# Attention stage of the fused block: the look-ahead high part moves from the vector to the scalar engine, and per-step work is reordered on the DMA, tensor, scalar and vector queues

A Trainium2 kernel in raw Bass, reviewed for correctness before it was run.

## The reference

~~~python
import numpy as np
import jax
import jax.numpy as jnp
def _softmax(x, axis=-1):
    return jax.nn.softmax(x, axis=axis)
def _gelu(x):
    return jax.nn.gelu(x, approximate=True)
def _silu(x):
    return jax.nn.silu(x)
def _sigmoid(x):
    return jax.nn.sigmoid(x)
def _layernorm(x, axis=-1, eps=1e-05):
    m = jnp.mean(x, axis=axis, keepdims=True)
    v = jnp.var(x, axis=axis, keepdims=True)
    return (x - m) / jnp.sqrt(v + eps)
def _scatter_add(tgt, idx, src, axis=0):
    return tgt.at[idx].add(src)
def _segment_sum(src, seg, n):
    return jax.ops.segment_sum(src, seg, n)
kernel_name = 'mk_prb_d1_jaxref_r4_65ac6d'
def setup_inputs(seed: int=0):
    np.random.seed(seed)
    _w = jnp.asarray
    def _L0_attn_setup():
        import jax, jax.numpy as jnp
        import numpy as np
        HEADS = 8
        DIM_HEAD = 64
        SCALE = DIM_HEAD ** (-0.5)
        key = jax.random.key(seed)
        k1, k2, k3 = jax.random.split(key, 3)
        B, N, D = (2, 512, 256)
        dim_inner = HEADS * DIM_HEAD
        x = jax.random.normal(k1, (B, N, D), dtype=jnp.float32)
        W_qkv = jax.random.normal(k2, (6 * dim_inner, D), dtype=jnp.float32) * 0.02
        W_out = jax.random.normal(k3, (D, dim_inner), dtype=jnp.float32) * 0.02
        return {'x': x, 'W_qkv': W_qkv, 'W_out': W_out}
    _L0_attn_in = _L0_attn_setup()
    def _L0_ffn_setup():
        import jax, jax.numpy as jnp
        import numpy as np
        DIM = 256
        HIDDEN = 768
        SCALE = 1.0 / 127.0
        def _dequant(w_int, dtype):
            return w_int.astype(dtype) * jnp.asarray(SCALE, dtype)
        key = jax.random.key(seed)
        k_x, k_g, k_u, k_d = jax.random.split(key, 4)
        x = jax.random.normal(k_x, (4, 512, DIM), dtype=jnp.float32)
        w_gate = jax.random.randint(k_g, (HIDDEN, DIM), -127, 128, dtype=jnp.int32)
        w_up = jax.random.randint(k_u, (HIDDEN, DIM), -127, 128, dtype=jnp.int32)
        w_down = jax.random.randint(k_d, (DIM, HIDDEN), -127, 128, dtype=jnp.int32)
        return {'x': x, 'w_gate': w_gate, 'w_up': w_up, 'w_down': w_down}
    _L0_ffn_in = _L0_ffn_setup()
    _d = {'L0_attn_x': _L0_attn_in['x'], 'L0_attn_W_qkv': _L0_attn_in['W_qkv'], 'L0_attn_W_out': _L0_attn_in['W_out'], 'L0_ffn_w_gate': _L0_ffn_in['w_gate'], 'L0_ffn_w_up': _L0_ffn_in['w_up'], 'L0_ffn_w_down': _L0_ffn_in['w_down']}
    _x0 = _d['L0_attn_x']
    _d['L0_attn_x'] = jax.random.normal(jax.random.fold_in(jax.random.key(seed), 1), (8, 512, 256), dtype=_x0.dtype)
    del _x0
    return _d
def reference(L0_attn_x, L0_attn_W_qkv, L0_attn_W_out, L0_ffn_w_gate, L0_ffn_w_up, L0_ffn_w_down):
    def _L0_attn_ref(x, W_qkv, W_out):
        import jax, jax.numpy as jnp
        import numpy as np
        HEADS = 8
        DIM_HEAD = 64
        SCALE = DIM_HEAD ** (-0.5)
        B, N, D = x.shape
        h, d = (HEADS, DIM_HEAD)
        qkvs = x @ W_qkv.T
        qkvs = qkvs.reshape(B, N, 6, h, d)
        qkvs = jnp.transpose(qkvs, (2, 0, 3, 1, 4))
        qu, ku, vu, qc, kc, vc = qkvs
        qu_s = qu * SCALE
        qc_s = qc * SCALE
        neg = -jnp.finfo(x.dtype).max
        causal_mask = jnp.triu(jnp.ones((N, N), dtype=bool), 1)
        term1 = jnp.einsum('bhid,bhjd->bhij', qc_s, vu)
        term1 = jnp.where(causal_mask, 0.0, term1)
        lookahead = jax.nn.sigmoid(jnp.einsum('bhid,bhjd->bhij', qu_s, ku))
        lookahead = jnp.where(causal_mask, lookahead, 0.0)
        Su = jnp.einsum('bhij,bhkj->bhik', term1, lookahead)
        Sc = jnp.einsum('bhid,bhjd->bhij', qc_s, kc)
        scores = Sc - jax.nn.silu(Su)
        scores = jnp.where(causal_mask, neg, scores)
        attn = jax.nn.softmax(scores, axis=-1)
        out = jnp.einsum('bhij,bhjd->bhid', attn, vc)
        out = jnp.transpose(out, (0, 2, 1, 3)).reshape(B, N, h * d)
        return out @ W_out.T
    def _L0_ffn_ref(x, w_gate, w_up, w_down):
        import jax, jax.numpy as jnp
        import numpy as np
        DIM = 256
        HIDDEN = 768
        SCALE = 1.0 / 127.0
        def _dequant(w_int, dtype):
            return w_int.astype(dtype) * jnp.asarray(SCALE, dtype)
        wg = _dequant(w_gate, x.dtype)
        wu = _dequant(w_up, x.dtype)
        wd = _dequant(w_down, x.dtype)
        gate = jnp.einsum('bsd,hd->bsh', x, wg)
        up = jnp.einsum('bsd,hd->bsh', x, wu)
        h = jax.nn.silu(gate) * up
        return jnp.einsum('bsh,dh->bsd', h, wd)
    x = L0_attn_x
    xn = _layernorm(x, axis=-1)
    x = x + _L0_attn_ref(xn, L0_attn_W_qkv, L0_attn_W_out) + _L0_ffn_ref(xn, L0_ffn_w_gate, L0_ffn_w_up, L0_ffn_w_down)
    return x
_drawn_inputs = setup_inputs
def setup_inputs(seed=0):
    import zlib
    import numpy as np
    out = dict(_drawn_inputs(seed))
    spreads = {}
    factors = {'L0_attn_W_qkv': 58.509, 'L0_attn_W_out': 57.19}
    for name, (base, spread) in spreads.items():
        noise = np.random.default_rng([zlib.crc32(name.encode()), seed]).standard_normal(out[name].shape)
        drawn = base * np.exp(spread * noise) if base else spread * noise
        out[name] = jnp.asarray(drawn.astype(out[name].dtype))
    for name, factor in factors.items():
        out[name] = (out[name] * factor).astype(out[name].dtype)
    return out
~~~

## The kernel before

This version passed the check below.

Parts that the change does not touch are left out, as marked.

~~~python
import numpy as np
import concourse.bass as bass
from concourse import mybir
from contextlib import ExitStack
F32 = mybir.dt.float32
F32R = mybir.dt.float32r
BF16 = mybir.dt.bfloat16
I32 = mybir.dt.int32
ALU = mybir.AluOpType
ACT = mybir.ActivationFunctionType
P = 128
BATCH, SEQ, DIM = 8, 512, 256
HEADS, DH = 8, 64
INNER = HEADS * DH
HIDDEN = 768
KD = DIM // P
TT = SEQ // P
PAIRS = HEADS // 2
EPS = 1e-5
QU, KU, VU, QC, KC, VC = range(6)
TRI = 1280
GROUP = [(0, 512), (512, 512), (1024, 256)]
WIDE = {4: 0, 3: 512, 1: 896, 2: 1024}
ROWS = [(4,), (3, 1), (2,)]
HIGH, LOW = 0, 1
PRODUCTS = [(HIGH, HIGH), (HIGH, LOW), (LOW, HIGH)]
LOOK_SCALE = 1.0 / 16
SU_SCALE = 1.0 / 32
KC_FACTOR = -4.0
MASKED = 2.0 ** 100
NO_SCORE = 3.0e38
def split_weights(nc, W_qkv, W_high, W_low):
# ... lines 33 to 36 left out
    with ctx:
        raw = ctx.enter_context(nc.sbuf_tensor("w_raw", [P, tiles, DIM], F32))
        ident = ctx.enter_context(nc.sbuf_tensor("w_ident", [P, P], F32))
        banks = [ctx.enter_context(nc.psum_tensor(f"w_bank{i}", [P, 512], F32)) for i in range(4)]
        loaded = [ctx.enter_context(nc.semaphore(f"w_loaded{i}")) for i in range(6)]
        zeroed = ctx.enter_context(nc.semaphore("w_zeroed"))
        ident_ready = ctx.enter_context(nc.semaphore("w_ident_ready"))
        turned = ctx.enter_context(nc.semaphore("w_turned"))
        high_done = ctx.enter_context(nc.semaphore("w_high_done"))
        low_done = ctx.enter_context(nc.semaphore("w_low_done"))
# ... lines 47 to 73 left out
        def _(act):
            for n in range(groups):
                t, k = divmod(n, KD)
                act.wait_ge(turned, n + 1)
                act.activation(W_high[:, k, t * INNER:(t + 1) * INNER], banks[n % 4][:, :], ACT.Copy,
                               scale=KC_FACTOR if t == KC else 1.0).then_inc(high_done, 1)
        @block.vector
        def _(dve):
# ... lines 82 to 88 left out
X_BANKS = 3
PROJ_ORDER = [QC, KC, QU, KU, VU]
FIRST, MIDDLE, LAST = range(3)
# ... lines 92 to 134 left out
X_PLAN = x_schedule()
def attention(nc, x, W_high, W_low, heads_out):
    ctx = ExitStack()
    with ctx:
        def sb(name, shape, dt):
            return ctx.enter_context(nc.sbuf_tensor(name, shape, dt))
        def pb(name):
            return ctx.enter_context(nc.psum_tensor(name, [P, 512], F32))
        def sem(name):
            return ctx.enter_context(nc.semaphore(name))
# ... lines 145 to 170 left out
        X = [pb(f"X{i}") for i in range(X_BANKS)]
        Su = [pb(f"Su{i}") for i in range(2)]
        Sc = [pb(f"Sc{i}") for i in range(2)]
        O = pb("O")
# ... lines 175 to 192 left out
        tanh_done = sem("tanh_done")
        tanh_masked = sem("tanh_masked")
        L_high = sem("L_high")
        L_ready = sem("L_ready")
        T_high = sem("T_high")
        T_low = sem("T_low")
        T_ready = sem("T_ready")
        scores_filled = sem("scores_filled")
        gate_done = sem("gate_done")
        silu_done = sem("silu_done")
# ... lines 203 to 212 left out
        def x_use(part, b, key):
# ... lines 214 to 217 left out
            n0, n1 = X_PLAN[FIRST][1][bank], X_PLAN[MIDDLE][1][bank]
            return bank, (b - 1) * n1 + n0 + nth if part == MIDDLE else (BATCH - 2) * n1 + n0 + nth
        def wait_before(eng, signal, value):
            eng.wait_ge(signal, value)
            eng.sem_inc(ticks, 1)
        def after(n, per, j):
            return n * per + j + 1
        def proj_count(q, t):
            return q * 5 + PROJ_ORDER.index(t) + 1
        def x_read(b, key):
            kind, s, n = key
            if kind == "XT":
                return xT_low, after(0 if s == "first" else b + 1, KD, n)
            if kind == "L":
                return tanh_done, after(b * HEADS + s, 3, n)
            if kind == "T":
                return T_low, after(b * HEADS + s, 3, n)
            if kind == "PT":
                return PT_low, after(b * HEADS + s - 2, 3, n)
            if kind == "V":
                return v_low, after(b, 4, 2 * (s // 4) + n)
            return proj_low, proj_count(b * PAIRS + (0 if s < 0 else s // 2 + 1), n)
        block = ctx.enter_context(nc.Block())
        def batches(eng, program):
            program(0, FIRST)
            with eng.Fori(1, BATCH - 1) as b:
                program(b, MIDDLE)
            program(BATCH - 1, LAST)
        def steps(part):
            return range(HEADS + (2 if part == LAST else 0))
        @block.sync
        def _(sp):
            def load_x(b):
                sp.dma_start(xb[:, :, :], x[bass.ds(b * SEQ, SEQ), :].rearrange("(n p) d -> p n d", p=P)) \
                  .then_inc(x_loaded, 16)
            def program(b, part):
                for s in steps(part):
                    g = b * HEADS + s
                    if s == 0 and part != LAST:
                        sp.wait_ge(xT_low, b * KD + KD)
                        sp.sem_inc(ticks, 1)
                        load_x(b + 1)
                    if s >= 2 or part != FIRST:
                        if s % 2 == 1:
                            par = ((s - 3) // 2) % 2
                            sp.wait_ge(o_copied, g - 1)
                            sp.sem_inc(ticks, 1)
                            sp.dma_start(heads_out[bass.ds((b * PAIRS + (s - 3) // 2) * P, P), :],
                                         o_s[:, par, :]).then_inc(o_stored[par], 16)
                    if s < HEADS and (s < 6 or part != LAST):
                        q = b * PAIRS + s // 2 + 1
                        if s % 2 == 0:
                            dup(QC, q, (s // 2 + 1) % 2)
                        else:
                            dup(QU, q, 0)
                if part == LAST:
                    sp.wait_ge(o_stored[0], 16 * BATCH * PAIRS // 2)
                    sp.wait_ge(o_stored[1], 16 * BATCH * PAIRS // 2)
            def dup(t, q, par):
                sp.wait_ge(proj_low, proj_count(q, t))
                sp.sem_inc(ticks, 1)
                tile, done = (qc_s[:, par], qc_twice) if t == QC else (qu_s[:, :], qu_twice)
                words = tile.bitcast(F32)
                sp.dma_start(words[DH:P, 0, :, :], words[0:DH, 0, :, :]).then_inc(done, 16)
                sp.dma_start(words[0:DH, 1, :, :], words[DH:P, 1, :, :]).then_inc(done, 16)
            load_x(0)
            dup(QC, 0, 0)
            dup(QU, 0, 0)
            batches(sp, program)
        @block.gpsimd
        def _(pool):
            pool.memset(ident[:, :], 0.0).then_inc(zeroed, 1)
            pool.memset(ident16[:, :], 0.0).then_inc(zeroed, 1)
# ... lines 291 to 302 left out
            def mask_tanh(g, j):
                wait_before(pool, tanh_done, after(g, 3, j))
                first, n = [(WIDE[4] + 384, 1), (WIDE[3] + 256, 2), (WIDE[2] + 128, 1)][j]
                v = tanh_l[:, first:first + n * P].rearrange("p (n c) -> p n c", n=n)
                pool.affine_select(out=v, in_=v, compare_op=ALU.is_ge, fill=-1.0, base=-1,
                                   pattern=[[0, n], [-1, P]], channel_multiplier=1).then_inc(tanh_masked, 1)
            def mask_T(g, par, j):
                wait_before(pool, T_low, after(g, 3, j))
                for i, w in enumerate(ROWS[j]):
                    v = T_s[:, par, :, WIDE[w]:WIDE[w] + P]
# ... lines 313 to 315 left out
            def norm(g, s, j):
                hp = s % 2
                wait_before(pool, inv_done, after(g, 3, j))
                for w in ROWS[j]:
                    v = prob[:, hp, WIDE[w]:WIDE[w] + w * P]
                    last = pool.tensor_scalar(v, v, inv[:, hp, w - 1:w], None, ALU.mult)
                last.then_inc(prob_ready, 1)
            def program(b, part):
                for s in steps(part)[0:HEADS + 1]:
                    g = b * HEADS + s
                    if s < HEADS:
                        for j in range(3):
                            mask_tanh(g, j)
                        for j in range(3):
                            mask_T(g, s % 2, j)
                    if s >= 1 or part != FIRST:
                        for j in range(3):
                            norm(g - 1, (s - 1) % HEADS, j)
                    if s == 4 and part != LAST:
                        rstd_of(b + 1)
            rstd_of(0)
            batches(pool, program)
        @block.tensor
        def _(pe):
# ... lines 340 to 352 left out
            def project(part, b, s, t, p):
# ... lines 354 to 356 left out
                for k in range(KD):
                    for a, c in PRODUCTS:
                        W = (W_high, W_low)[a]
# ... lines 360 to 363 left out
            def values(part, b, s, n):
                bank, filled = into_x(part, b, ("V", s, n))
                cols = slice(VC * INNER + (s // 4) * 2 * P, VC * INNER + (s // 4 + 1) * 2 * P)
                for i in range(2):
                    tok = slice((2 * n + i) * P, (2 * n + i + 1) * P)
                    m = 0
                    for k in range(KD):
                        for a, c in PRODUCTS:
                            W = (W_high, W_low)[c]
# ... lines 373 to 376 left out
            def look_ahead(part, b, s):
                for j in range(3):
                    bank, filled = into_x(part, b, ("L", s, j))
                    for w in ROWS[j]:
                        J, at = w - 1, WIDE[w] - GROUP[j][0]
                        for a in (HIGH, LOW):
                            last = pe.matmul(bank[:, at:at + w * P], ku_s[:, s % 2, J * P:(J + 1) * P],
                                             qu_s[:, s % 2, a, 0:w * P], start=(a == 0), stop=(a == 1))
                    last.then_inc(filled, 1)
            def term1(part, b, s):
                par = (s // 2) % 2
                for j in range(3):
                    bank, filled = into_x(part, b, ("T", s, j))
                    for w in ROWS[j]:
                        J, at = TT - w, WIDE[w] - GROUP[j][0]
                        for a in (HIGH, LOW):
                            last = pe.matmul(bank[:, at:at + w * P], vu_s[:, s % 2, J * P:(J + 1) * P],
                                             qc_s[:, par, s % 2, a, J * P:SEQ], start=(a == 0), stop=(a == 1))
                    last.then_inc(filled, 1)
            def scores(g, s, j):
                hp, par, slot = s % 2, (s // 2) % 2, (s + j) % 2
                if not (isinstance(g, int) and 3 * g + j < 2):
                    pe.wait_ge(scores_emptied, 3 * g + j - 1)
                for w in ROWS[j]:
                    I, at = w - 1, WIDE[w] - GROUP[j][0]
                    for a in (HIGH, LOW):
                        pe.matmul(Sc[slot][:, at:at + w * P], qc_s[:, par, hp, a, I * P:(I + 1) * P],
                                  kc_s[:, par, hp, 0:w * P], start=(a == 0), stop=False)
                    pe.matmul(Sc[slot][:, at + I * P:at + w * P], ident16[:, :], mask16[:, :],
                              start=False, stop=True)
                if j == 0:
                    pe.wait_ge(T_ready, after(g, 3, 2))
                    pe.wait_ge(L_ready, after(g, 3, 2))
                for w in ROWS[j]:
                    I, at = w - 1, WIDE[w] - GROUP[j][0]
                    for J in range(I, -1, -1):
                        to = WIDE[TT - J] + (I - J) * P
                        for n, (a, c) in enumerate(PRODUCTS):
                            last = pe.matmul(Su[slot][:, at:at + (J + 1) * P], T_s[:, hp, a, to:to + P],
                                             L_s[:, hp, c, WIDE[J + 1]:WIDE[J + 1] + (J + 1) * P],
                                             start=(J == I and n == 0), stop=(J == 0 and n == 2))
                last.then_inc(scores_filled, 1)
            def turn_probs(part, b, s, g):
                hp = s % 2
                pe.wait_ge(prob_ready, after(g, 3, 2))
                for j in range(3):
                    bank, filled = into_x(part, b, ("PT", s, j))
                    for w in ROWS[j]:
                        K, at = TT - w, WIDE[w] - GROUP[j][0]
                        for I in range(K, TT):
                            last = pe.transpose(bank[:, at + (I - K) * P:at + (I - K + 1) * P],
# ... lines 428 to 430 left out
            def attend(s, g):
                slot = (s - 2) % HEADS
                if not (isinstance(g, int) and g == 0):
                    pe.wait_ge(o_copied, g)
                pe.wait_ge(PT_low, after(g, 3, 2))
                cols = slice((slot // 2 % 2) * P, (slot // 2 % 2 + 1) * P)
                for K in range(TT):
# ... lines 438 to 441 left out
                                         start=(K == 0 and n == 0), stop=(K == TT - 1 and n == 2))
                last.then_inc(o_filled, 1)
            def program(b, part):
                for s in steps(part):
                    g = b * HEADS + s
                    back1 = (s >= 1 or part != FIRST) and s <= HEADS
                    back2 = s >= 2 or part != FIRST
                    q = b * PAIRS + s // 2
                    ahead = s < HEADS and (s < 6 or part != LAST)
                    if back1:
                        scores(g - 1, (s - 1) % HEADS, 0)
                    if s < HEADS:
                        if s % 2 == 0:
                            pe.wait_ge(proj_low, proj_count(q, VU))
                            pe.wait_ge(qu_twice, (q + 1) * 32)
                            pe.wait_ge(qc_twice, (q + 1) * 32)
                        look_ahead(part, b, s)
                        term1(part, b, s)
                        if s == 6 and part != LAST:
                            transpose_x(part, b, s, b + 1)
                    if back1:
                        scores(g - 1, (s - 1) % HEADS, 1)
                    if s % 2 == 1 and ahead:
                        project(part, b, s, QU, (s // 2 + 1) % PAIRS)
                    if back2:
                        turn_probs(part, b, s, g - 2)
                    if back1:
                        scores(g - 1, (s - 1) % HEADS, 2)
                    if ahead:
                        if s == 6:
                            pe.wait_ge(xT_low, (b + 1) * KD + KD)
                        for t in ((KU, VU) if s % 2 else (QC, KC)):
                            project(part, b, s, t, (s // 2 + 1) % PAIRS)
                    if s < HEADS and s % 4 == 0:
                        for n in range(2):
                            values(part, b, s, n)
                    if back2:
                        if (s - 2) % 4 == 0 and s >= 0:
                            pe.wait_ge(v_low, 4 * b + 2 * ((s - 2) // 4) + 2)
                        attend(s, g - 2)
            pe.wait_ge(consts, 4)
# ... lines 483 to 488 left out
        def _(act):
# ... lines 490 to 493 left out
            def high_xT(part, b, s):
                for k in range(KD):
                    bank = from_x(part, b, ("XT", s, k))
                    act.activation(xT[:, HIGH, k, :], bank[:, :], ACT.Copy).then_inc(xT_high, 1)
            def high_proj(part, b, s, t, par):
                bank = from_x(part, b, ("proj", s, t))
                for h in range(2):
                    rows = slice(h * DH, (h + 1) * DH)
                    dst = {KU: ku_s[rows, h, :], VU: vu_s[rows, h, :], KC: kc_s[rows, par, h, :],
                           QU: qu_s[rows, h, HIGH, :], QC: qc_s[rows, par, h, HIGH, :]}[t]
                    last = act.activation(dst, bank[rows, :], ACT.Copy)
                last.then_inc(proj_high, 1)
            def high_values(part, b, s, n):
                bank = from_x(part, b, ("V", s, n))
                act.activation(v_s[:, s // 4, HIGH, 2 * n:2 * n + 2, :], bank[:, :].rearrange("p (n c) -> p n c", n=2),
                               ACT.Copy).then_inc(v_high, 1)
            def tanh_of_L(part, b, s, g, j):
                bank = from_x(part, b, ("L", s, j))
                c, n = GROUP[j]
                if not (isinstance(g, int) and g == 0):
                    act.wait_ge(L_ready, after(g - 1, 3, j))
                act.activation(tanh_l[:, c:c + n], bank[:, 0:n], ACT.Tanh, scale=LOOK_SCALE).then_inc(tanh_done, 1)
            def high_T(part, b, s, g, j):
                bank = from_x(part, b, ("T", s, j))
                c, n = GROUP[j]
                if not (isinstance(g, int) and g < 2):
                    act.wait_ge(scores_filled, after(g - 2, 3, 2))
                act.activation(T_s[:, s % 2, HIGH, c:c + n], bank[:, 0:n], ACT.Copy).then_inc(T_high, 1)
            def gate_of(g, s, j):
                c, n = GROUP[j]
                if not (isinstance(g, int) and g == 0):
                    act.wait_ge(scores_emptied, after(g - 1, 3, j))
                act.wait_ge(scores_filled, after(g, 3, j))
                act.activation(gate[:, c:c + n], Su[(s + j) % 2][:, 0:n], ACT.Tanh, scale=SU_SCALE) \
                   .then_inc(gate_done, 1)
            def exp_of(g, s, j):
                hp = s % 2
                act.wait_ge(scores_emptied, after(g, 3, j))
                for w in ROWS[j]:
                    v = prob[:, hp, WIDE[w]:WIDE[w] + w * P]
                    last = act.activation(v, v, ACT.Exp, bias=least[:, hp, w - 1:w], scale=-1.0,
                                          accum_out=total[:, hp, w - 1:w])
                last.then_inc(exp_done, 1)
            def high_PT(part, b, s, g, j):
                bank = from_x(part, b, ("PT", s, j))
                c, n = GROUP[j]
                if not (isinstance(g, int) and g == 0):
                    act.wait_ge(o_filled, g)
                act.activation(PT_s[:, HIGH, c:c + n], bank[:, 0:n], ACT.Copy).then_inc(PT_high, 1)
            def copy_o(b, s, g):
                slot = (s - 2) % HEADS
                rows, par = slice((slot % 2) * DH, (slot % 2 + 1) * DH), (slot // 2) % 2
                act.wait_ge(o_filled, g + 1)
                if slot % 2 == 0 and not (isinstance(b, int) and b * PAIRS + (s - 2) // 2 < 2):
                    act.wait_ge(o_stored[par], ((b * PAIRS + (s - 2) // 2 - par) // 2) * 16
                                if isinstance(b, int) else (b * (PAIRS // 2) + ((s - 2) // 2 - par) // 2) * 16)
                act.activation(o_s[rows, par, :], O[rows, :], ACT.Copy).then_inc(o_copied, 1)
            def program(b, part):
                for s in steps(part):
                    g = b * HEADS + s
                    back1 = (s >= 1 or part != FIRST) and s <= HEADS
                    back2 = s >= 2 or part != FIRST
                    ahead = s < HEADS and (s < 6 or part != LAST)
                    par = (s // 2 + 1) % 2
                    s1 = (s - 1) % HEADS
                    if back1:
                        gate_of(g - 1, s1, 0)
                    if s < HEADS:
                        for j in range(3):
                            tanh_of_L(part, b, s, g, j)
                        for j in range(3):
                            high_T(part, b, s, g, j)
                    if back1:
                        exp_of(g - 1, s1, 0)
                    if s == 6 and part != LAST:
                        high_xT(part, b, s)
                    if back1:
                        gate_of(g - 1, s1, 1)
                    if s % 2 == 1 and ahead:
                        high_proj(part, b, s, QU, par)
                    if back2:
                        for j in range(3):
                            high_PT(part, b, s, g - 2, j)
                    if back1:
                        exp_of(g - 1, s1, 1)
                        gate_of(g - 1, s1, 2)
                    if ahead:
                        for t in ((KU, VU) if s % 2 else (QC, KC)):
                            high_proj(part, b, s, t, par)
                    if s < HEADS and s % 4 == 0:
                        for n in range(2):
                            high_values(part, b, s, n)
                    if back1:
                        exp_of(g - 1, s1, 2)
                    if back2:
                        copy_o(b, s, g - 2)
# ... lines 590 to 594 left out
        def _(dve):
            def x_bank(part, key):
                return X[X_PLAN[part][0][key][0]]
            def low_xT(part, b, s, nb):
                for k in range(KD):
                    bank = x_bank(part, ("XT", s, k))
                    dve.wait_ge(xT_high, nb * KD + k + 1)
                    dve.tensor_tensor(xT[:, LOW, k, :], bank[:, :], xT[:, HIGH, k, :].bitcast(F32), ALU.subtract) \
                       .then_inc(xT_low, 1)
            def low_proj(part, b, s, t, par, q):
                bank = x_bank(part, ("proj", s, t))
                dve.wait_ge(proj_high, proj_count(q, t))
                for h in range(2):
                    rows, other = slice(h * DH, (h + 1) * DH), slice((1 - h) * DH, (2 - h) * DH)
                    high, out = {KU: (ku_s[rows, h, :], ku_s[other, h, :]),
                                 VU: (vu_s[rows, h, :], vu_s[other, h, :]),
                                 KC: (kc_s[rows, par, h, :], kc_s[other, par, h, :]),
                                 QU: (qu_s[rows, h, HIGH, :], qu_s[rows, h, LOW, :]),
                                 QC: (qc_s[rows, par, h, HIGH, :], qc_s[rows, par, h, LOW, :])}[t]
                    last = dve.tensor_tensor(out, bank[rows, :], high.bitcast(F32), ALU.subtract)
                last.then_inc(proj_low, 1)
            def low_values(part, b, s, n):
                bank = x_bank(part, ("V", s, n))
                dve.wait_ge(v_high, 4 * b + 2 * (s // 4) + n + 1)
                dve.tensor_tensor(v_s[:, s // 4, LOW, 2 * n:2 * n + 2, :],
                                  bank[:, :].rearrange("p (n c) -> p n c", n=2),
                                  v_s[:, s // 4, HIGH, 2 * n:2 * n + 2, :].bitcast(F32), ALU.subtract) \
                   .then_inc(v_low, 1)
            def high_L(g, s, j):
                c, n = GROUP[j]
                dve.wait_ge(tanh_masked, after(g, 3, j))
                if not (isinstance(g, int) and g < 2):
                    dve.wait_ge(scores_filled, after(g - 2, 3, 2))
                dve.tensor_scalar(L_s[:, s % 2, HIGH, c:c + n], tanh_l[:, c:c + n], 1.0, None, ALU.add) \
                   .then_inc(L_high, 1)
            def low_L(g, s, j):
                c, n = GROUP[j]
                dve.wait_ge(L_high, after(g, 3, j))
                dve.scalar_tensor_tensor(L_s[:, s % 2, LOW, c:c + n], tanh_l[:, c:c + n], 1.0,
                                         L_s[:, s % 2, HIGH, c:c + n].bitcast(F32), ALU.add, ALU.subtract) \
                   .then_inc(L_ready, 1)
            def low_T(part, b, s, g, j):
                bank = x_bank(part, ("T", s, j))
                c, n = GROUP[j]
                dve.wait_ge(T_high, after(g, 3, j))
                dve.tensor_tensor(T_s[:, s % 2, LOW, c:c + n], bank[:, 0:n],
                                  T_s[:, s % 2, HIGH, c:c + n].bitcast(F32), ALU.subtract) \
                   .then_inc(T_low, 1)
            def silu_of(g, s, j):
                c, n = GROUP[j]
                dve.wait_ge(gate_done, after(g, 3, j))
                dve.scalar_tensor_tensor(gate[:, c:c + n], gate[:, c:c + n], 1.0, Su[(s + j) % 2][:, 0:n],
                                         ALU.add, ALU.mult).then_inc(silu_done, 1)
            def minus_scores(g, s, j):
                hp = s % 2
                wait_before(dve, silu_done, after(g, 3, j))
                if j == 0 and not (isinstance(g, int) and g < 2):
                    wait_before(dve, PT_high, after(g - 2, 3, 2))
                for w in ROWS[j]:
                    at = WIDE[w] - GROUP[j][0]
                    last = dve.tensor_tensor_reduce(prob[:, hp, WIDE[w]:WIDE[w] + w * P],
                                                    Sc[(s + j) % 2][:, at:at + w * P],
                                                    gate[:, WIDE[w]:WIDE[w] + w * P], SU_SCALE, NO_SCORE,
                                                    ALU.add, ALU.min, least[:, hp, w - 1:w])
                last.then_inc(scores_emptied, 1)
            def inverse(g, s, j):
                hp = s % 2
                for i, w in enumerate(ROWS[j]):
                    if i == 0:
                        dve.wait_ge(exp_done, after(g, 3, j))
                    last = dve.reciprocal(inv[:, hp, w - 1:w], total[:, hp, w - 1:w])
                last.then_inc(inv_done, 1)
            def low_PT(part, b, s, g, j):
                bank = x_bank(part, ("PT", s, j))
                c, n = GROUP[j]
                dve.wait_ge(PT_high, after(g, 3, j))
                dve.tensor_tensor(PT_s[:, LOW, c:c + n], bank[:, 0:n],
                                  PT_s[:, HIGH, c:c + n].bitcast(F32), ALU.subtract) \
                   .then_inc(PT_low, 1)
            def x_stats(nb):
# ... lines 675 to 683 left out
                dve.wait_ge(agg_done, nb + 1)
                dve.tensor_scalar(var_eps[:, :], mean_var[:, :, 1], EPS, None, ALU.add).then_inc(var_done, 1)
            def x_norm(nb):
                for n in range(TT):
                    if n == 0:
                        dve.wait_ge(rstd_done, nb + 1)
                    last = dve.tensor_scalar(xb[:, n, :], xb[:, n, :], mean_var[:, n, 0:1], rstd[:, n:n + 1],
                                             ALU.subtract, ALU.mult)
                last.then_inc(xn_done, 1)
            def program(b, part):
                for s in steps(part):
                    g = b * HEADS + s
                    back1 = (s >= 1 or part != FIRST) and s <= HEADS
                    back2 = s >= 2 or part != FIRST
                    ahead = s < HEADS and (s < 6 or part != LAST)
                    par, q = (s // 2 + 1) % 2, b * PAIRS + s // 2 + 1
                    s1 = (s - 1) % HEADS
                    if back1:
                        silu_of(g - 1, s1, 0)
                    for j in range(3 if s < HEADS else 1):
                        if s < HEADS:
                            high_L(g, s, j)
                        if j == 0 and back1:
                            minus_scores(g - 1, s1, 0)
                        if s < HEADS:
                            low_L(g, s, j)
                    if s < HEADS:
                        for j in range(3):
                            low_T(part, b, s, g, j)
                    if s == 6 and part != LAST:
                        low_xT(part, b, s, b + 1)
                    if back1:
                        silu_of(g - 1, s1, 1)
                        inverse(g - 1, s1, 0)
                        minus_scores(g - 1, s1, 1)
                    if s % 2 == 1 and ahead:
                        low_proj(part, b, s, QU, par, q)
                    if back2:
                        low_PT(part, b, s, g - 2, 0)
                        low_PT(part, b, s, g - 2, 1)
                    if back1:
                        silu_of(g - 1, s1, 2)
                    if back2:
                        low_PT(part, b, s, g - 2, 2)
                    if back1:
                        minus_scores(g - 1, s1, 2)
                        inverse(g - 1, s1, 1)
                    if ahead:
                        for t in ((KU, VU) if s % 2 else (QC, KC)):
                            low_proj(part, b, s, t, par, q)
                    if s < HEADS and s % 4 == 0:
                        for n in range(2):
                            low_values(part, b, s, n)
                    if back1:
                        inverse(g - 1, s1, 2)
                    if s == 3 and part != LAST:
                        x_stats(b + 1)
                    if s == 5 and part != LAST:
                        x_norm(b + 1)
            x_stats(0)
            x_norm(0)
            low_xT(FIRST, 0, "first", 0)
            for t in PROJ_ORDER:
                low_proj(FIRST, 0, -1, t, 0, 0)
            batches(dve, program)
def ffn_and_sum(nc, x, w_gate, w_up, w_down, W_out, heads_out, out):
    HT = HIDDEN // P
    OT = INNER // P
    ctx = ExitStack()
    with ctx:
        def sb(name, shape, dt):
            return ctx.enter_context(nc.sbuf_tensor(name, shape, dt))
        def sem(name):
            return ctx.enter_context(nc.semaphore(name))
# ... lines 758 to 782 left out
        def pb(name):
            return ctx.enter_context(nc.psum_tensor(name, [P, 512], F32))
        G = [pb(f"f_G{i}") for i in range(2)]
        U = [pb(f"f_U{i}") for i in range(2)]
        Y = [pb(f"f_Y{i}") for i in range(2)]
        XT = [pb(f"f_XT{i}") for i in range(2)]
# ... lines 789 to 948 left out
        def _(act):
            for n, (which, blocks, high, _, factor) in enumerate(weight_groups):
                act.wait_ge(w_turned, n + 1)
                act.activation(high, shaped(bank_of(n, blocks), high), ACT.Copy, scale=factor).then_inc(w_high, 1)
            def high_xT(b):
                for k in range(KD):
                    act.wait_ge(xT_filled, b * KD + k + 1)
                    act.activation(xT[:, HIGH, k, :], XT[k][:, :], ACT.Copy).then_inc(xT_high, 1)
            def tanh_of(b, m):
                act.wait_ge(gu_filled, b * HT + m + 1)
# ... lines 959 to 961 left out
            def high_h(b, m):
                act.wait_ge(hidden_done, b * HT + m + 1)
                act.activation(h_s[:, HIGH, m, :], act_s[:, m % 2, :], ACT.Copy).then_inc(h_high, 1)
            def high_o(b):
                act.wait_ge(o_loaded, b * 16 + 16)
                act.activation(o_s[:, HIGH, :, :], o_in[:, :, :], ACT.Copy).then_inc(o_high, 1)
            def program(b, part):
                for m in range(HT):
# ... lines 970 to 980 left out
        def _(dve):
            def x_norm(nb):
# ... lines 983 to 991 left out
                dve.wait_ge(agg_done, nb + 1)
                dve.tensor_scalar(var_eps[:, :], mean_var[:, :, 1], EPS, None, ALU.add).then_inc(var_done, 1)
            def x_scale(nb):
                for n in range(TT):
# ... lines 996 to 999 left out
                last.then_inc(xn_done, 1)
            def low_xT(b):
                for k in range(KD):
                    dve.wait_ge(xT_high, b * KD + k + 1)
                    dve.tensor_tensor(xT[:, LOW, k, :], XT[k][:, :], xT[:, HIGH, k, :].bitcast(F32), ALU.subtract) \
                       .then_inc(xT_low, 1)
            def hidden(b, m):
                a = act_s[:, m % 2, :]
                dve.wait_ge(tanh_done, b * HT + m + 1)
                dve.scalar_tensor_tensor(a, a, 1.0, G[m % 2][:, :], ALU.add, ALU.mult).then_inc(gated, 1)
                dve.wait_ge(gated, b * HT + m + 1)
                dve.tensor_tensor(a, a, U[m % 2][:, :], ALU.mult).then_inc(hidden_done, 1)
# ... lines 1012 to 1019 left out
            def sum_y(b):
                for i in range(2):
# ... lines 1022 to 1026 left out
                    dve.tensor_tensor(y_s[:, 2 * i:2 * i + 2, :], Y[i][:, :].rearrange("p (n c) -> p n c", n=2),
                                      xres[:, 2 * i:2 * i + 2, :], ALU.add).then_inc(y_done, 1)
            def program(b, part):
                for m in range(HT):
# ... lines 1031 to 1044 left out
            for n, (nat, raw) in enumerate(((nat_gate, raw_gate), (nat_up, raw_up), (nat_down, raw_down))):
                dve.wait_ge(w_loaded[n], 16)
                dve.tensor_scalar(nat[:, :, :], raw[:, :, :], 1.0 / 127.0, None, ALU.mult).then_inc(dequantized, 1)
            x_scale(0)
            for n, (which, blocks, high, low, factor) in enumerate(weight_groups):
# ... lines 1050 to 1054 left out
def build(nc, x, W_qkv, W_out, w_gate, w_up, w_down, out):
    x_rows = x.rearrange("b n d -> (b n) d")
    out_rows = out.rearrange("b n d -> (b n) d")
    heads_out = nc.dram_tensor("heads_out", [BATCH * INNER, SEQ], F32).ap()
    with ExitStack() as ctx:
        W_high = ctx.enter_context(nc.sbuf_tensor("W_high", [P, KD, 6 * INNER], F32R))
        W_low = ctx.enter_context(nc.sbuf_tensor("W_low", [P, KD, 6 * INNER], F32R))
# ... lines 1062 to 1064 left out
_INS = ["L0_attn_x", "L0_attn_W_qkv", "L0_attn_W_out", "L0_ffn_w_gate", "L0_ffn_w_up", "L0_ffn_w_down"]
def kernel(**inputs):
# ... lines 1067 to 1070 left out
    for name in _INS:
        a = np.ascontiguousarray(inputs[name])
        arrays[f"in_{name}"] = a
        args.append(nc.dram_tensor(f"in_{name}", a.shape, mybir.dt.from_np(a.dtype), kind="ExternalInput").ap())
    out = nc.dram_tensor("out", (BATCH, SEQ, DIM), F32, kind="ExternalOutput").ap()
# ... lines 1076 to 1079 left out
~~~

## The change

The change shortens the vector engine's critical path in the attention pipeline. The rounded high part of `1 + tanh` is now made on the scalar engine by a `Copy` with an immediate bias, between the copies of term1. The vector queue alternates `low_T` and `low_L`, so `minus_scores` for the previous head starts sooner. The transposes of the next batch's x move behind the second score group on all three engines, and the half-swapping DMAs of QC and QU go out before the store of the head outputs.

~~~diff
--- before.py
+++ after.py
@@ -256,21 +256,21 @@
                     if s == 0 and part != LAST:
                         sp.wait_ge(xT_low, b * KD + KD)
                         sp.sem_inc(ticks, 1)
                         load_x(b + 1)
+                    if s < HEADS and (s < 6 or part != LAST):
+                        q = b * PAIRS + s // 2 + 1
+                        if s % 2 == 0:
+                            dup(QC, q, (s // 2 + 1) % 2)
+                        else:
+                            dup(QU, q, 0)
                     if s >= 2 or part != FIRST:
                         if s % 2 == 1:
                             par = ((s - 3) // 2) % 2
                             sp.wait_ge(o_copied, g - 1)
                             sp.sem_inc(ticks, 1)
                             sp.dma_start(heads_out[bass.ds((b * PAIRS + (s - 3) // 2) * P, P), :],
                                          o_s[:, par, :]).then_inc(o_stored[par], 16)
-                    if s < HEADS and (s < 6 or part != LAST):
-                        q = b * PAIRS + s // 2 + 1
-                        if s % 2 == 0:
-                            dup(QC, q, (s // 2 + 1) % 2)
-                        else:
-                            dup(QU, q, 0)
                 if part == LAST:
                     sp.wait_ge(o_stored[0], 16 * BATCH * PAIRS // 2)
                     sp.wait_ge(o_stored[1], 16 * BATCH * PAIRS // 2)
             def dup(t, q, par):
@@ -456,12 +456,12 @@
                             pe.wait_ge(qu_twice, (q + 1) * 32)
                             pe.wait_ge(qc_twice, (q + 1) * 32)
                         look_ahead(part, b, s)
                         term1(part, b, s)
-                        if s == 6 and part != LAST:
-                            transpose_x(part, b, s, b + 1)
                     if back1:
                         scores(g - 1, (s - 1) % HEADS, 1)
+                    if s == 6 and part != LAST:
+                        transpose_x(part, b, s, b + 1)
                     if s % 2 == 1 and ahead:
                         project(part, b, s, QU, (s // 2 + 1) % PAIRS)
                     if back2:
                         turn_probs(part, b, s, g - 2)
@@ -518,8 +518,13 @@
                 c, n = GROUP[j]
                 if not (isinstance(g, int) and g < 2):
                     act.wait_ge(scores_filled, after(g - 2, 3, 2))
                 act.activation(T_s[:, s % 2, HIGH, c:c + n], bank[:, 0:n], ACT.Copy).then_inc(T_high, 1)
+            def high_L(g, s, j):
+                c, n = GROUP[j]
+                act.wait_ge(tanh_masked, after(g, 3, j))
+                act.activation(L_s[:, s % 2, HIGH, c:c + n], tanh_l[:, c:c + n], ACT.Copy, bias=1.0) \
+                   .then_inc(L_high, 1)
             def gate_of(g, s, j):
                 c, n = GROUP[j]
                 if not (isinstance(g, int) and g == 0):
                     act.wait_ge(scores_emptied, after(g - 1, 3, j))
@@ -562,14 +567,15 @@
                         for j in range(3):
                             tanh_of_L(part, b, s, g, j)
                         for j in range(3):
                             high_T(part, b, s, g, j)
+                            high_L(g, s, j)
                     if back1:
                         exp_of(g - 1, s1, 0)
+                    if back1:
+                        gate_of(g - 1, s1, 1)
                     if s == 6 and part != LAST:
                         high_xT(part, b, s)
-                    if back1:
-                        gate_of(g - 1, s1, 1)
                     if s % 2 == 1 and ahead:
                         high_proj(part, b, s, QU, par)
                     if back2:
                         for j in range(3):
@@ -619,15 +625,8 @@
                 dve.tensor_tensor(v_s[:, s // 4, LOW, 2 * n:2 * n + 2, :],
                                   bank[:, :].rearrange("p (n c) -> p n c", n=2),
                                   v_s[:, s // 4, HIGH, 2 * n:2 * n + 2, :].bitcast(F32), ALU.subtract) \
                    .then_inc(v_low, 1)
-            def high_L(g, s, j):
-                c, n = GROUP[j]
-                dve.wait_ge(tanh_masked, after(g, 3, j))
-                if not (isinstance(g, int) and g < 2):
-                    dve.wait_ge(scores_filled, after(g - 2, 3, 2))
-                dve.tensor_scalar(L_s[:, s % 2, HIGH, c:c + n], tanh_l[:, c:c + n], 1.0, None, ALU.add) \
-                   .then_inc(L_high, 1)
             def low_L(g, s, j):
                 c, n = GROUP[j]
                 dve.wait_ge(L_high, after(g, 3, j))
                 dve.scalar_tensor_tensor(L_s[:, s % 2, LOW, c:c + n], tanh_l[:, c:c + n], 1.0,
@@ -699,24 +698,24 @@
                     par, q = (s // 2 + 1) % 2, b * PAIRS + s // 2 + 1
                     s1 = (s - 1) % HEADS
                     if back1:
                         silu_of(g - 1, s1, 0)
-                    for j in range(3 if s < HEADS else 1):
-                        if s < HEADS:
-                            high_L(g, s, j)
-                        if j == 0 and back1:
-                            minus_scores(g - 1, s1, 0)
-                        if s < HEADS:
-                            low_L(g, s, j)
                     if s < HEADS:
-                        for j in range(3):
-                            low_T(part, b, s, g, j)
-                    if s == 6 and part != LAST:
-                        low_xT(part, b, s, b + 1)
+                        low_T(part, b, s, g, 0)
+                    if back1:
+                        minus_scores(g - 1, s1, 0)
+                    if s < HEADS:
+                        low_L(g, s, 0)
+                        low_T(part, b, s, g, 1)
+                        low_L(g, s, 1)
+                        low_T(part, b, s, g, 2)
+                        low_L(g, s, 2)
                     if back1:
                         silu_of(g - 1, s1, 1)
                         inverse(g - 1, s1, 0)
                         minus_scores(g - 1, s1, 1)
+                    if s == 6 and part != LAST:
+                        low_xT(part, b, s, b + 1)
                     if s % 2 == 1 and ahead:
                         low_proj(part, b, s, QU, par, q)
                     if back2:
                         low_PT(part, b, s, g - 2, 0)
~~~

## The check

The check is the build for the chip, then a run in the instruction-level simulator with its race detector on. The run must end, and the outputs must be finite and agree with the reference within bounds. The ways it can end:

A. it passes
B. a data race: two accesses to the same memory (SBUF, PSUM or DRAM) that nothing orders, a PSUM bank conflict among them
C. a semaphore race: a wait that different increments can meet, or an increment or clear that is not ordered with a wait and can change what the wait sees
D. deadlock or hang: instructions wait on each other for ever, whether the build finds the cycle, the simulator stops, or the run times out
E. NaN or inf turns up in an output or on the way
F. wrong values: finite, but they differ from the reference by more than the check allows
G. a read of memory that was never written or still holds another tile's data, or an access out of bounds
H. the build refuses the kernel: no space, an operand or instruction that the hardware rules do not allow, or a check of the builder such as low-precision accumulation
I. the chip stops the program with an error

## The review, before the run

**`L_s`, the buffer whose writer changed.** ACT now writes HIGH, DVE writes LOW, and PE reads both in `scores`.
- The deleted vector version held `dve.wait_ge(scores_filled, after(g - 2, 3, 2))`. The new `high_L` has no such wait.
- In ACT program order, `high_T(part, b, s, g, j)` comes directly before `high_L(g, s, j)`. It waits for that same value whenever g ≥ 2, so the HIGH overwrite is ordered.
- DVE's LOW write waits for `L_high` at `after(g, 3, j)`. ACT gives that only after its own wait, so PE's reads of head g-2 come first through the chain.
- The HIGH reads in `low_L(g-2)` reach ACT through `L_ready`, PE and `scores_filled`.

**`T_s` LOW.** `low_T` also lost the cover of the deleted DVE wait. It waits for `T_high`, and `high_T` has already waited for `scores_filled` of g-2. `low_PT` already relies on the same kind of chain, through `PT_high` and `o_filled`.

**`tanh_l`.**
- ACT writes it, Pool masks the diagonal blocks, and ACT reads it after `act.wait_ge(tanh_masked, after(g, 3, j))`.
- Group 1's mask covers columns 768 to 1023, and `high_L` for group 0 reads 0 to 511, so they are disjoint.
- The next head's tanh waits for `L_ready` of g-1, which follows both readers.

**Counts.** `L_high`, `T_low` and `L_ready` still rise three times per head in order j = 0, 1, 2, each from one engine. At s = 8 of the last part only `minus_scores(…, 0)` remains from that block, as before.

**Deadlock: ACT now waits on Pool.**
- `mask_tanh(g, 0)` needs `tanh_done`, already issued by ACT. It also needs Pool to have finished step s-1, whose last norm needs `inverse(g-2, 2)` and so `exp_of(g-2, 2)`. All of that belongs to step s-1.
- DVE's `low_T(0)` now precedes `minus_scores(g-1, 0)`. It needs `T_high(g, 0)`, which ACT issues before `exp_of(g-1, 0)`, the consumer of `scores_emptied`.
- PE reaches term1 without needing that `minus_scores`. `scores(g-1, 0)` waits for 3(g-1)-1 and `scores(g-1, 1)` for 3(g-1), both met in step s-1. Only `scores(g-1, 2)` needs it.
- `low_L` and `low_T` for j = 1, 2 need only ACT work placed before `exp_of(…, 0)`.

**Transposes at s = 6.**
- PE runs `scores(1)` then `transpose_x`. ACT runs `gate_of(1)` then `high_xT`. DVE runs `minus_scores(1)` then `low_xT`. The three orders agree.
- Scores do not use the X banks, and QU is not projected at an even step. The bank sequence stays L, T, XT, PT, QC, KC, so the unchanged plan still fits.
- PE still waits for `xT_low` before projecting the next batch. Old xT reads precede the transposes in PE order.

**SP.**
- Only the QU duplicate passes a store. It no longer sits behind `o_copied`, but `proj_low` still orders it.
- The projection is issued after `look_ahead(s)`. The Trainium skill's TensorE page says matmuls finish in program order, so the old `qu_s` reads are over.
- No input to that projection in step s needs the store in step s. `copy_o` for pair p needs the store from step 2p-1 and runs at step 2p+2.
- The `(q + 1) * 32` waits still require both DMAs.

**PSUM.** `low_T(j)` reads its bank after `T_high(j)`, while ACT moves to another bank. PE refills after `T_low`. Su and Sc keep their guards.

**Numerics and operands.** This place deserves the least trust: `ACT.Copy, bias=1.0`. The Trainium skill's ScalarE page gives `func(scale * in + bias)` with immediates allowed and fp32 arithmetic. A masked -1 becomes exactly 0. `low_L` subtracts whatever rounded high was stored, so a small rounding difference is compensated. If Copy dropped the bias, LOW would be near 1 and the missing LOW×LOW product would matter. The builder could also refuse this form, but the kernel already uses `Copy` with an immediate `scale` in `split_weights`.

No new buffer, shape or uninitialised read appears.

Chances: A 0.88, B 0.03, C 0.01, D 0.02, E 0.005, F 0.025, G 0.005, H 0.02, I 0.005.
Forecast: A.

## The result

The version passed the check.

## Which parts matter

Each of these was run through the same check:

- the change without its part at lines 260 to 260 (from `if s >= 2 or part != FIRST:`) of the kernel before: deadlocked ("DeadlockException: Deadlock detected! / simulate(): machine quiescent with 6 timeline(s) still parked — deadlock: /   core 0 I-1496: parked on SemWait { wait: SyncWait { sync_type: semaphore, id: 128, ant_name: Some("qu_twice"), wait_mode: sem_ge_imm, wait_value: Some(64), wait_reg: None }, receive_overhead_ns: 12 }")
- the change without its part at lines 623 to 629 (from `def high_L(g, s, j):`) of the kernel before: passed the check

## Why

The version passed the build, the run with the race detector, and the comparison with the reference. What follows is read from the code, because the two reduced runs test little of it.

**`L_s`, whose HIGH half changed writer.** Slot `s % 2` was last read by the `scores` matmuls of head g-2. The deleted vector `high_L` waited for `scores_filled` at `after(g - 2, 3, 2)`, which is 3g-3. On the scalar queue at least two earlier waits cover that value:
- `high_T(part, b, s, g, j)`, directly ahead, waits for 3g-3.
- `gate_of(g - 1, s1, 0)` at the top of the step waits for `after(g - 1, 3, 0)`, which is 3g-2.

The LOW write follows through `dve.wait_ge(L_high, after(g, 3, j))`.

**`tanh_l`.** Pool masks columns 384–511, 768–1023 and 1152–1279, each range inside its own group. `act.wait_ge(tanh_masked, after(g, 3, j))` orders the new scalar read after the mask of the same group. Waiting for `tanh_done` there instead would have left that read unordered with Pool's `affine_select` (not run). The next overwrite waits for `L_ready` of g-1, which follows both readers.

**`T_s` LOW.** Removing the vector `high_L` removed a wait ahead of `low_T`. `low_T` is still behind `T_high`, which the scalar engine gives only after its own `scores_filled` wait. `silu_of(g - 1, s1, 0)` also stands ahead of it and depends on the gate.

**The new vector order.** On the scalar queue `high_T(g, 0)` stands before `exp_of(g - 1, s1, 0)`. On the vector queue `low_T(part, b, s, g, 0)` stands before `minus_scores(g - 1, s1, 0)`. Had the `exp_of` call been placed above the `high_T` loop, `exp_of` would wait for `scores_emptied` from `minus_scores`. That sits behind `low_T`, which waits for the `T_high` queued behind `exp_of`: a cycle (not run). The new wait of the scalar engine on Pool closes no loop. Pool issues all three `mask_tanh` before `mask_T` and `norm`, and each waits for `tanh_done`, which the scalar engine has already given; the Pool work queued ahead of them belongs to earlier steps.

**The duplicating DMAs.** The run without the part at line 260 keeps the deletion of the old `dup` calls and leaves out their new place, so the step loop contains none. Before `batches`, `dup(QU, 0, 0)` raises `qu_twice` by 16 twice, to 32. At s = 2 of batch 0, q is 1, and the tensor engine waits at `pe.wait_ge(qu_twice, (q + 1) * 32)` for 64. The increments to 64 should come from `dup(QU, 1, 0)` on the sync queue at s = 1, which that run lacks. This matches the parked wait on `qu_twice` with value 64. It shows that the calls are needed, not that their order against the store matters.

**The removed definition.** Leaving the vector `high_L` at lines 623 to 629 in place passed. Nothing calls it after the change, so this run says nothing about the dropped wait.

**Numbers.** The check accepted `ACT.Copy, bias=1.0`. `low_L` forms `1 + tanh - HIGH` from the stored HIGH, so a small difference in rounding is taken up by LOW. A lost bias would leave LOW near 1, and `PRODUCTS` has no LOW×LOW term (not run).

**Not settled.** No run isolates the move of `transpose_x`, the vector reordering, or any single wait. That the X-bank plan still fits depends partly on `x_schedule` and `into_x`, which are not printed in full. Whether any of this saves time is not shown.

## On a chip

The pass does not show that the chip applies the immediate bias in `ACT.Copy, bias=1.0` as the simulator does. The Trainium skill's page "ScalarE: Activation LUTs" gives the general form `func(scale * in + bias)`, but no chip run of this kernel is shown. Timing on the chip is likewise open.

## The review in hindsight

The forecast was right. The deciding step followed the deleted wait to the new queue: "It waits for that same value whenever g ≥ 2, so the HIGH overwrite is ordered." The line holds, and the same question was then put to `T_s` LOW, a buffer whose writer `low_T` the diff moves but does not edit.

The deadlock walk was also sound. It compared the place of `T_high(g, 0)` before `exp_of(g-1, 0)` with the new vector order, and that pair is one place where a cycle could have closed.

The review did not notice that `gate_of(g - 1, s1, 0)`, earlier in the same scalar step, already waits for 3g-2. The overwrite therefore does not hang on `high_T` coming first. This makes the argument stronger and changes nothing in the verdict.

On the X banks, "the unchanged plan still fits" leans on lines that are not printed; the pass is consistent with it.

## What to carry to other kernels

When an instruction moves to another engine, list every wait that stood before it on the old queue. Find the wait, directly ahead or earlier on the new queue, that replaces each one for the moved instruction, and the wait on the old queue that now covers the later ones that leaned on the old wait.
When queues are reordered, write the order of producer and consumer on each engine side by side and look for a cycle.
When code moves within a queue, recount the semaphore: the run that kept the deletion of the `dup` calls without their new place stopped at a wait for 64.
